# A change to a kernel

A Trainium2 kernel in raw Bass. Each change is traced through the code before it is run; then its result is given, and at the end why.

## The inputs

From the reference program:

~~~python
kernel_name = 'mk_xattn_ffn_d2_seqx_r8_f94c9b'
~~~

The reference program's inputs, by name, type and shape:

~~~text
x: float32 [128, 64, 128]
ctx_1024: float32 [128, 64, 128]
L0_xattn_Wq: float32 [128, 512]
L0_xattn_Wk: float32 [128, 512]
L0_xattn_Wv: float32 [128, 512]
L0_xattn_Wo: float32 [512, 128]
L0_xattn_bo: float32 [128]
L0_ffn_scale: float32 [128]
L0_ffn_gate_w: float32 [16, 128]
L0_ffn_gate_b: float32 [16]
L0_ffn_mlp1_w: float32 [16, 256, 128]
L0_ffn_mlp1_b: float32 [16, 256]
L0_ffn_mlp2_w: float32 [16, 128, 128]
L0_ffn_mlp2_b: float32 [16, 128]
L1_xattn_Wq: float32 [128, 128]
L1_xattn_Wk: float32 [128, 128]
L1_xattn_Wv: float32 [128, 128]
L1_xattn_Wo: float32 [128, 128]
L1_xattn_bo: float32 [128]
L1_ffn_choice: float32 [8, 128]
L1_ffn_W1: float32 [8, 128, 512]
L1_ffn_W2: float32 [8, 512, 128]
~~~

## The kernel

This version passes the check below. Parts that the changes do not touch are left out, as marked.

~~~python
from contextlib import ExitStack
import concourse.bass as bass
from concourse import mybir
F32 = mybir.dt.float32
F32R = mybir.dt.float32r
ALU = mybir.AluOpType
ACT = mybir.ActivationFunctionType
AX = mybir.AxisListType
P = 128
D = 128
SEQ = 64
TILE = 512
SUBS = TILE // P
ROWS = TILE // SEQ
H0, DH0 = 8, 64
H1, DH1 = 16, 8
E0, K0 = 16, 4
E1, K1, F1 = 8, 2, 512
C1 = F1 // P
EPS = 1e-5
ALPHA, LIMIT = 1.702, 7.0
LOW = -3.0e38
COST = dict(k0=640, v0=900, k1=880, v1=900, T=500, S0=900, PT0=500, PV0=900, gate=500, rT=900, rb=900,
            h0=640, y0=870, q1=880, S1=1800, PT1=1000, PV1=1500, oT=500, wo=900, h1=640, y1=870)
def attention_and_first_experts():
    steps = [("ctx_split", 0), ("ln_stats", 1), ("ln_apply", 1)]
    for j in range(H0):
        steps += [("k0", j), ("v0", j)]
        if j == 3:
            steps += [("T", 1)]
    for j in range(SUBS + 3):
        if 0 <= j - 2 < SUBS:
            steps += [("PT0", j - 2)]
        if j < SUBS:
            steps += [("S0", j), ("sub0", j)]
        if 0 <= j - 1 < SUBS:
            steps += [("norm0", j - 1)]
        if 0 <= j - 3 < SUBS:
            steps += [("PV0", j - 3)]
    steps += [("res0", 0), ("ln_stats", 2), ("k1", 0), ("ln_apply", 2), ("T", 2), ("gate", 0)]
    steps += [("route_a", 0), ("h0", 0), ("route_b", 0), ("h0", 1), ("route_c", 0), ("s0", 0), ("rT", 0),
              ("rb", 0)]
    for e in range(2, E0 + 3):
        if e < E0:
            steps += [("h0", e)]
        if e - 1 < E0:
            steps += [("s0", e - 1)]
        if e - 2 < E0:
            steps += [("y0", e - 2)]
        if 0 <= e - 3 < E0:
            steps += [("acc0", e - 3)]
    steps += [("ln_stats", 3), ("ln_apply", 3), ("v1", 0), ("v1", 1), ("T", 3), ("q1", 0)]
    for j in range(SUBS + 3):
        if 0 <= j - 2 < SUBS:
            steps += [("PT1", j - 2)]
        if j < SUBS:
            steps += [("S1", j), ("sub1", j)]
        if 0 <= j - 1 < SUBS:
            steps += [("norm1", j - 1)]
        if 0 <= j - 3 < SUBS:
            steps += [("PV1", j - 3)]
    steps += [("oT", 0), ("wo", 0), ("res1", 0), ("ln_stats", 4), ("ln_apply", 4), ("T", 4), ("gate", 1),
              ("route_a", 1), ("route_b", 1), ("route_c", 1)]
    return steps
def second_experts():
    steps = []
    for j in range(E1 * C1 + 2):
        if j < E1 * C1:
            steps += [("h1", j), ("s1", j)]
        if j >= 2:
            steps += [("y1", j - 2)]
            if (j - 2) % C1 == C1 - 1:
                steps += [("acc1", (j - 2) // C1)]
    return steps + [("store", 0)]
def woven(a, b, lead):
    total_a = sum(COST.get(n, 0) for n, _ in a) - lead
    total_b = sum(COST.get(n, 0) for n, _ in b)
    out, done_a, done_b, at = [], -lead, 0, 0
    for name, j in a:
        out.append(("A", name, j))
        done_a += COST.get(name, 0)
        while at < len(b) and done_b * total_a <= done_a * total_b and done_a > 0:
            out.append(("B", *b[at]))
            done_b += COST.get(b[at][0], 0)
            at += 1
    return out + [("B", *s) for s in b[at:]]
A_STEPS = attention_and_first_experts()
B_STEPS = second_experts()
WOVEN = woven(A_STEPS, B_STEPS, 4000)
def banks_of(name, j):
    if name in ("k0", "h0"):
        return [j % 2]
    if name in ("v0", "y0"):
        return [2 + j % 2]
    if name == "v1":
        return [1 + j]
    if name in ("k1", "q1", "gate", "oT"):
        return [0]
    if name in ("rT", "wo"):
        return [1]
    if name == "rb":
        return [2]
    if name == "T":
        return [4]
    if name == "S0":
        return [j % 2]
    if name == "PT0":
        return [2 + j % 2]
    if name == "S1":
        return [0, 1]
    if name == "PT1":
        return [2, 3]
    if name in ("PV0", "PV1"):
        return [4] if j == SUBS - 1 else []
    if name == "h1":
        return [5 + j % 2]
    if name == "y1":
        return [7] if j % C1 == C1 - 1 else []
    return []
ROUTE_STEPS, POOL_STEPS = 8, 9
USES = {b: [s for s in A_STEPS + B_STEPS if b in banks_of(*s)] for b in range(8)}
def use(bank, name, j, t):
    return t * len(USES[bank]) + USES[bank].index((name, j)) + 1
def xffn_kernel(nc, x, ctxT, wq0T, wk0T, wv0T, wo0, bo0, scale0, gw0T, gb0, w10T, b10, w20T, b20,
                wq1T, wk1T, wv1T, wo1T, bo1, gw1T, w11, w21, out):
    TILES = x.shape[0]
    with ExitStack() as ctx:
        def sb(name, shape, dt=F32):
            return ctx.enter_context(nc.sbuf_tensor(name, shape, dt))
        def sem(name):
            return ctx.enter_context(nc.semaphore(name))
# ... lines 132 to 139 left out
        w21_sb = sb("w21_sb", [P, E1 * C1, D])
# ... lines 141 to 144 left out
        gw0 = sb("gw0", [P, E0])
        gw1 = sb("gw1", [P, E1])
        b1c = sb("b1c", [P, E0])
        b2r = sb("b2r", [E0, D])
# ... lines 149 to 154 left out
        minus_half = sb("minus_half", [P, SUBS])
        ctx_t = sb("ctx_t", [P, TILE])
        op_hi = sb("op_hi", [P, TILE], F32R)
        op_lo = sb("op_lo", [P, TILE], F32R)
        in1_hi = sb("in1_hi", [P, TILE], F32R)
        in1_lo = sb("in1_lo", [P, TILE], F32R)
        x_in = sb("x_in", [P, SUBS, D])
        x1 = sb("x1", [P, SUBS, D])
        x3 = sb("x3", [P, SUBS, D])
        acc = sb("acc", [P, SUBS, D])
        z = sb("z", [P, SUBS, D])
        tz = sb("tz", [P, SUBS, D])
        zT = sb("zT", [P, TILE])
        kp = sb("kp", [P, H0, TILE])
        vp = sb("vp", [P, ROWS, TILE])
        Kb = sb("Kb", [P, H1, TILE])
        ex = sb("ex", [P, 2, 2 * TILE])
        pt = sb("pt", [P, 2, 2 * TILE])
        th1 = sb("th1", [P, 2, TILE])
        s1 = sb("s1", [P, 3, TILE])
        g0, th0, s0 = vp[:, 0:2, :], vp[:, 2:4, :], vp[:, 4:6, :]
        V1, qT, o1 = kp[:, 0:2, :], kp[:, 2, :], kp[:, 3, :]
        oT, kT = kp[:, 4, :], vp[:, 6, :]
        rT = vp[0:E0, 7, :]
        raw11, raw10 = Kb[:, 0:8, :], Kb[:, 8:12, :]
        st = sb("st", [P, SUBS, 6])
        mv = sb("mv", [P, SUBS, 2])
        ve = sb("ve", [P, SUBS])
        rstd = sb("rstd", [P, SUBS])
        ms = sb("ms", [P, SUBS])
        rt = sb("rt", [P, SUBS])
        mx = sb("mx", [P, 2, H1])
        sm = sb("sm", [P, 2, H1])
        ri = sb("ri", [P, 2, H1])
        gl0 = sb("gl0", [P, SUBS, E0 + 8 - K0])
        gl1 = sb("gl1", [P, SUBS, E1 + 8 - K1])
        m8 = sb("m8", [P, SUBS, 8])
        mt0 = sb("mt0", [P, SUBS, 8])
        mt1 = sb("mt1", [P, SUBS, 8])
        rep = sb("rep", [P, SUBS, E0 + 8])
        gd = sb("gd", [P, SUBS, E0])
        msk = sb("msk", [P, SUBS, E0])
        gs = sb("gs", [P, SUBS])
        gr = sb("gr", [P, SUBS])
        r0 = sb("r0", [P, SUBS, E0])
        r1 = sb("r1", [P, SUBS, E1])
        ps01 = ctx.enter_context(nc.psum_tensor("ps01", [P, 2, TILE], F32))
        ps23 = ctx.enter_context(nc.psum_tensor("ps23", [P, 2, TILE], F32))
        ps4 = ctx.enter_context(nc.psum_tensor("ps4", [P, TILE], F32))
        ps56 = ctx.enter_context(nc.psum_tensor("ps56", [P, 2, TILE], F32))
        ps7 = ctx.enter_context(nc.psum_tensor("ps7", [P, TILE], F32))
        BANK = [ps01[:, 0, :], ps01[:, 1, :], ps23[:, 0, :], ps23[:, 1, :], ps4[:, :],
                ps56[:, 0, :], ps56[:, 1, :], ps7[:, :]]
        full = [sem(f"full{b}") for b in range(8)]
        free = [sem(f"free{b}") for b in range(8)]
        loaded = {n: sem(f"loaded_{n}") for n in ("qk0", "vo0", "w1s", "w10", "w11", "small", "w20", "w21")}
        x_loaded, ctx_loaded, stored = sem("x_loaded"), sem("ctx_loaded"), sem("stored")
# ... lines 212 to 228 left out
        exp_done = sem("exp_done")
        sum_done = sem("sum_done")
        inv_done = sem("inv_done")
        prob_ready = sem("prob_ready")
        x1z_ready = sem("x1z_ready")
        route_step = sem("route_step")
        gexp_done = sem("gexp_done")
        route_ready = sem("route_ready")
# ... lines 237 to 240 left out
        SOFT = 2 * SUBS
        def at_least(eng, s, value):
            if not isinstance(value, int) or value > 0:
                eng.wait_ge(s, value)
        def wait_full(eng, b, name, j, t):
            eng.wait_ge(full[b], use(b, name, j, t))
        def wait_emptied(eng, b, name, j, t):
            at_least(eng, free[b], use(b, name, j, t))
        def wait_free(eng, b, name, j, t):
            at_least(eng, free[b], use(b, name, j, t) - 1)
        def wait_apart(eng, s, value):
            eng.wait_ge(s, value)
            eng.sem_inc(waited_apart, 1)
        def first(t):
            return isinstance(t, int) and t == 0
        def one(t):
            return slice(t, t + 1) if isinstance(t, int) else bass.ds(t, 1)
        def tiles(eng, step):
            for name, j in A_STEPS:
                step(name, j, 0)
            for part, name, j in WOVEN:
                step(name, j, 1 if part == "A" else 0)
            with eng.Fori(1, TILES - 2) as i:
                for part, name, j in WOVEN:
                    step(name, j, i + 1 if part == "A" else i)
            for part, name, j in WOVEN:
                step(name, j, TILES - 1 if part == "A" else TILES - 2)
            for name, j in B_STEPS:
                step(name, j, TILES - 1)
        block = ctx.enter_context(nc.Block())
        @block.sync
        def _(sp):
            def load_tile(t):
                sp.dma_start(ctx_t[:, :], ctxT[one(t)].rearrange("o p n -> (o p) n")).then_inc(ctx_loaded, 16)
                sp.dma_start(x_in[:, :, :], x[one(t)].rearrange("o p s d -> (o p) s d")).then_inc(x_loaded, 16)
            sp.dma_start(ex[0:DH0, 0, :], wk0T).then_inc(loaded["qk0"], 16)
            sp.dma_start(ex[0:DH0, 1, :], wq0T).then_inc(loaded["qk0"], 16)
            sp.dma_start(pt[0:DH0, 0, :], wv0T).then_inc(loaded["vo0"], 16)
            sp.dma_start(pt[0:DH0, 1, :], wo0).then_inc(loaded["vo0"], 16)
# ... lines 280 to 290 left out
            sp.dma_start(w20[:, :, :], w20T).then_inc(loaded["w20"], 16)
            sp.dma_start(w21_sb[:, :, :], w21).then_inc(loaded["w21"], 16)
            def step(name, j, t):
                if name == "k1":
# ... lines 295 to 303 left out
                elif name == "store":
                    wait_emptied(sp, 7, "y1", E1 * C1 - 1, t)
                    sp.dma_start(out[one(t)].rearrange("o p s d -> (o p) s d"), acc[:, :, :]).then_inc(stored, 16)
            tiles(sp, step)
            sp.wait_ge(stored, 16 * TILES)
        @block.tensor
        def _(pe):
            def mm3(dst, l_hi, l_lo, r_hi, r_lo):
                pe.matmul(dst, l_hi, r_lo, start=True, stop=False)
                pe.matmul(dst, l_lo, r_hi, start=False, stop=False)
                return pe.matmul(dst, l_hi, r_hi, start=False, stop=True)
# ... lines 315 to 327 left out
            def step(name, j, t):
# ... lines 329 to 336 left out
                elif name == "v0":
                    b = 2 + j % 2
                    if first(t) and j == 0:
                        pe.wait_ge(prep_a, 2)
                    wait_free(pe, b, name, j, t)
                    row = ctx_t[:, SEQ * j:SEQ * j + SEQ]
                    pe.matmul(BANK[b][0:SEQ, :], row, Cw[:, 0, :, :], start=True, stop=True)
                    pe.matmul(BANK[b][SEQ:P, :], row, Cw[:, 1, :, :], start=True, stop=True).then_inc(full[b], 1)
                elif name == "k1":
                    if first(t):
# ... lines 347 to 349 left out
                elif name == "T":
                    pe.wait_ge(z_ready, 4 * t + j)
                    wait_free(pe, 4, name, j, t)
                    src = tz if j == 2 else z
                    for s in range(SUBS):
                        mm = pe.transpose(BANK[4][:, P * s:P * s + P], src[:, s, :], ident[:, :])
                    mm.then_inc(full[4], 1)
                elif name == "S0":
                    b = j % 2
                    if j == 0:
                        wait_emptied(pe, 4, "T", 1, t)
                        wait_emptied(pe, 1, "k0", H0 - 1, t)
                    wait_free(pe, b, name, j, t)
                    for r in range(2):
                        tok = slice(P * j + SEQ * r, P * j + SEQ * r + SEQ)
                        mm = pe.matmul(BANK[b][SEQ * r:SEQ * r + SEQ, :], zT[:, tok], kp[:, :, tok],
                                       start=True, stop=True)
                    mm.then_inc(full[b], 1)
                elif name == "PT0":
                    b = 2 + j % 2
                    pe.wait_ge(prob_ready, SOFT * t + j + 1)
                    wait_free(pe, b, name, j, t)
                    for i in range(H0 // 2):
                        mm = pe.transpose(BANK[b][:, P * i:P * i + P], ex[:, j % 2, P * i:P * i + P], ident[:, :])
                    mm.then_inc(full[b], 1)
                elif name == "PV0":
                    wait_emptied(pe, 2 + j % 2, "PT0", j, t)
                    if j == 0:
                        wait_free(pe, 4, name, SUBS - 1, t)
                    for i in range(H0 // 2):
                        for r in range(2):
                            mm = pe.matmul(BANK[4][SEQ * r:SEQ * r + SEQ, P * j:P * j + P],
                                           pt[:, j % 2, P * i + SEQ * r:P * i + SEQ * r + SEQ],
                                           vp[:, 2 * j + r, P * i:P * i + P],
                                           start=(i == 0), stop=(i == H0 // 2 - 1), skip_group_check=True)
                    if j == SUBS - 1:
                        mm.then_inc(full[4], 1)
                elif name == "gate":
                    wait_emptied(pe, 4, "T", 4 if j else 2, t)
                    wait_free(pe, 0, name, j, t)
                    if first(t) and j == 0:
                        pe.wait_ge(loaded["small"], 128)
                    n = E1 if j else E0
                    for s in range(SUBS):
                        mm = pe.matmul(BANK[0][:, n * s:n * s + n], zT[:, P * s:P * s + P],
                                       gw1[:, :] if j else gw0[:, :], start=True, stop=True, skip_group_check=True)
                    mm.then_inc(full[0], 1)
                elif name == "rT":
# ... lines 398 to 427 left out
                elif name == "v1":
                    wait_free(pe, 1 + j, name, j, t)
                    if first(t) and j == 0:
                        pe.wait_ge(prep_v, 4)
                    for n in range(ROWS // 2):
                        tok = slice(SEQ * (4 * j + n), SEQ * (4 * j + n) + SEQ)
                        for r in range(2):
                            mm = pe.matmul(BANK[1 + j][SEQ * r:SEQ * r + SEQ, P * n:P * n + P], ctx_t[:, tok],
                                           wv1[:, r, :], start=True, stop=True, skip_group_check=True)
                    mm.then_inc(full[1 + j], 1)
                elif name == "q1":
                    wait_emptied(pe, 4, "T", 3, t)
                    wait_free(pe, 0, name, j, t)
                    pe.matmul(BANK[0], wq1[:, :], zT[:, :], start=True, stop=True).then_inc(full[0], 1)
                elif name == "S1":
                    if j == 0:
                        wait_emptied(pe, 0, "q1", 0, t)
                        pe.wait_ge(banded, 16 * H1 * (t + 1))
                    for b in range(2):
                        wait_free(pe, b, name, j, t)
                        for r in range(2):
                            tok = slice(P * j + SEQ * r, P * j + SEQ * r + SEQ)
                            mm = pe.matmul(BANK[b][SEQ * r:SEQ * r + SEQ, :], qT[:, tok], Kb[:, 8 * b:8 * b + 8, tok],
                                           start=True, stop=True)
                        mm.then_inc(full[b], 1)
                elif name == "PT1":
                    pe.wait_ge(prob_ready, SOFT * t + SUBS + j + 1)
                    for b in (2, 3):
                        wait_free(pe, b, name, j, t)
                        for i in range(4):
                            col = P * (4 * (b - 2) + i)
                            mm = pe.transpose(BANK[b][:, P * i:P * i + P], ex[:, j % 2, col:col + P], ident[:, :])
                        mm.then_inc(full[b], 1)
                elif name == "PV1":
                    wait_emptied(pe, 3, "PT1", j, t)
                    if j == 0:
                        wait_free(pe, 4, name, SUBS - 1, t)
                    for i in range(H1 // 2):
                        for r in range(2):
                            row = 2 * j + r
                            col = P * (row % 4) + 16 * i
                            mm = pe.matmul(BANK[4][SEQ * r:SEQ * r + SEQ, P * j + 16 * i:P * j + 16 * i + 16],
                                           pt[:, j % 2, P * i + SEQ * r:P * i + SEQ * r + SEQ],
                                           V1[:, row // 4, col:col + 16], start=True, stop=True,
                                           skip_group_check=True)
                    if j == SUBS - 1:
                        mm.then_inc(full[4], 1)
                elif name == "oT":
                    wait_emptied(pe, 4, "PV1", SUBS - 1, t)
                    wait_free(pe, 0, name, j, t)
                    for s in range(SUBS):
                        mm = pe.transpose(BANK[0][:, P * s:P * s + P], o1[:, P * s:P * s + P], ident[:, :])
                    mm.then_inc(full[0], 1)
                elif name == "wo":
# ... lines 482 to 486 left out
                    mm.then_inc(full[1], 1)
                elif name == "h1":
                    b = 5 + j % 2
                    if j == 0:
                        pe.wait_ge(split_ready, 3 * t + 3)
                    wait_free(pe, b, name, j, t)
                    mm3(BANK[b], w11_hi[:, j, :], w11_lo[:, j, :], in1_hi[:, :], in1_lo[:, :]).then_inc(full[b], 1)
                elif name == "y1":
                    c = j % C1
                    wait_emptied(pe, 5 + j % 2, "h1", j, t)
                    if c == 0:
                        wait_free(pe, 7, name, j + C1 - 1, t)
                    if first(t) and j == 0:
                        pe.wait_ge(prep_a, 4)
                    for s in range(SUBS):
                        mm = pe.matmul(BANK[7][:, P * s:P * s + P], s1[:, j % 3, P * s:P * s + P], w21_sb[:, j, :],
                                       start=(c == 0 and s == 0), stop=(c == C1 - 1), skip_group_check=True)
                    if c == C1 - 1:
                        mm.then_inc(full[7], 1)
            tiles(pe, step)
        @block.scalar
        def _(act):
            act.wait_ge(prep_products, 1)
            act.activation(A_hi[:, :, :], ps01[:, :, :].rearrange("p a (b d) -> p (a b) d", d=D), ACT.Copy,
                           scale=DH0 ** -0.5).then_inc(prep_a, 1)
            act.wait_ge(prep_products, 2)
            act.activation(Cw[:, :, :, :], ps23[:, :, :].rearrange("p a (b d) -> p a b d", d=D),
                           ACT.Copy).then_inc(prep_a, 1)
            def copy_out(b, dst, name, j, t, **how):
                wait_full(act, b, name, j, t)
                act.activation(dst, BANK[b], ACT.Copy, **how).then_inc(free[b], 1)
            def step(name, j, t):
                if name == "k0":
                    copy_out(j % 2, kp[:, j, :], name, j, t)
                elif name == "v0":
                    copy_out(2 + j % 2, vp[:, j, :], name, j, t)
                elif name == "k1":
                    copy_out(0, kT, name, j, t)
                    if first(t):
                        act.wait_ge(loaded["w20"], 16)
                        act.activation(w20[:, :, :], w20[:, :, :], ACT.Copy,
                                       scale=(LIMIT + 1.0) / 2).then_inc(prep_a, 1)
                        act.wait_ge(loaded["w21"], 16)
                        act.activation(w21_sb[:, :, :], w21_sb[:, :, :], ACT.Copy, scale=0.5).then_inc(prep_a, 1)
                elif name == "T":
                    if j == 1:
                        at_least(act, split_ready, 3 * t)
                    copy_out(4, zT[:, :], name, j, t, **({"scale": scale_c[:, 0:1]} if j == 2 else {}))
                elif name in ("sub0", "sub1"):
                    n = j % 2
                    if name == "sub0":
                        wait_emptied(act, n, "S0", j, t)
                        e = ex[:, n, 0:TILE]
                    else:
                        wait_emptied(act, 1, "S1", j, t)
                        e = ex[:, n, :]
                    act.activation(e, e, ACT.Exp).then_inc(exp_done, 1)
                elif name == "PT0":
                    copy_out(2 + j % 2, pt[:, j % 2, 0:TILE], name, j, t)
                elif name == "PT1":
                    for b in (2, 3):
                        copy_out(b, pt[:, j % 2, TILE * (b - 2):TILE * (b - 1)], name, j, t)
                elif name == "route_b":
                    n = E1 if j else E0
                    act.wait_ge(route_step, ROUTE_STEPS * (2 * t + j) + 3)
                    act.activation(gd[:, :, 0:n], gd[:, :, 0:n], ACT.Exp).then_inc(gexp_done, 1)
                elif name == "rT":
                    wait_full(act, 1, name, j, t)
                    act.activation(rT, BANK[1][0:E0, :], ACT.Copy).then_inc(free[1], 1)
                elif name == "h0":
                    wait_emptied(act, j % 2, name, j, t)
                    act.activation(th0[:, j % 2, :], g0[:, j % 2, :], ACT.Tanh, scale=ALPHA / 2)\
                       .then_inc(th0_ready, 1)
                elif name == "v1":
                    copy_out(1 + j, V1[:, j, :], name, j, t)
                elif name == "q1":
                    copy_out(0, qT, name, j, t, scale=DH1 ** -0.5)
                elif name == "PV1" and j == SUBS - 1:
                    copy_out(4, o1, name, j, t)
                elif name == "oT":
                    copy_out(0, oT, name, j, t)
                elif name == "h1":
                    wait_full(act, 5 + j % 2, name, j, t)
                    act.activation(th1[:, j % 2, :], BANK[5 + j % 2], ACT.Tanh, scale=0.5).then_inc(th1_ready, 1)
            tiles(act, step)
        @block.vector
        def _(dve):
            dve.wait_ge(prep_a, 1)
            dve.scalar_tensor_tensor(out=A_lo[:, :, :], in0=ps01[:, :, :].rearrange("p a (b d) -> p (a b) d", d=D),
                                     scalar=DH0 ** -0.5, in1=A_hi[:, :, :].bitcast(F32), op0=ALU.mult,
                                     op1=ALU.subtract).then_inc(prep_v, 1)
            def softmax_shift(b, heads, e, name, j, t, n):
                wait_full(dve, b, name, j, t)
                s = BANK[b].rearrange("p (h m) -> p h m", h=8)
                m = mx[:, j % 2, 8 * (b if heads == H1 else 0):][:, 0:8]
                dve.tensor_reduce(m, s, AX.X, ALU.max).then_inc(max_done, 1)
                dve.wait_ge(max_done, n)
                dve.tensor_tensor(e.rearrange("p (h m) -> p h m", h=8), s,
                                  m.unsqueeze(2).to_broadcast([P, 8, SEQ]), ALU.subtract).then_inc(free[b], 1)
            def step(name, j, t):
                if name == "ln_stats":
                    src = x_in if j == 1 else x1 if j < 4 else x3
                    if j == 1:
                        dve.wait_ge(x_loaded, 16 * t + 16)
                    elif j == 2:
                        wait_emptied(dve, 4, "PV0", SUBS - 1, t)
                    elif j == 3:
                        wait_emptied(dve, 3, "y0", E0 - 1, t)
                    else:
                        wait_emptied(dve, 1, "wo", 0, t)
                    for s in range(SUBS):
# ... lines 598 to 603 left out
                elif name == "ln_apply":
# ... lines 605 to 608 left out
                    for s in range(SUBS):
                        ins = dve.tensor_scalar(z[:, s, :], src[:, s, :], mv[:, s, 0:1], rstd[:, s:s + 1],
                                                ALU.subtract, ALU.mult)
                    if j == 2:
                        for s in range(SUBS):
                            ins = dve.tensor_scalar(tz[:, s, :], src[:, s, :], mv[:, s, 0:1], rt[:, s:s + 1],
                                                    ALU.subtract, ALU.mult)
                    ins.then_inc(z_ready, 1)
                    if first(t) and j == 1:
                        dve.wait_ge(loaded["w11"], 16)
                        raw = raw11.rearrange("p a (b f) -> p (a b) f", f=P)
# ... lines 620 to 624 left out
                        for r in range(2):
                            pairs = wv1[:, r, :].rearrange("p (i r d) -> p i r d", r=2, d=DH1)
                            ins = dve.memset(pairs[:, :, 1 - r, :], 0.0)
                        ins.then_inc(prep_v, 1)
                elif name == "sub0":
                    softmax_shift(j % 2, H0, ex[:, j % 2, 0:TILE], "S0", j, t, 3 * SUBS * t + j + 1)
                elif name == "sub1":
                    for b in range(2):
                        softmax_shift(b, H1, ex[:, j % 2, TILE * b:TILE * b + TILE], "S1", j, t,
                                      3 * SUBS * t + SUBS + 2 * j + b + 1)
                elif name in ("norm0", "norm1"):
                    h, k = (H0, j) if name == "norm0" else (H1, SUBS + j)
                    n = SOFT * t + k + 1
                    dve.wait_ge(exp_done, n)
                    dve.tensor_reduce(sm[:, j % 2, 0:h], ex[:, j % 2, 0:SEQ * h].rearrange("p (h m) -> p h m", h=h),
                                      AX.X, ALU.add).then_inc(sum_done, 1)
                    dve.wait_ge(sum_done, n)
                    dve.reciprocal(ri[:, j % 2, 0:h], sm[:, j % 2, 0:h]).then_inc(inv_done, 1)
                elif name == "res0":
                    wait_full(dve, 4, "PV0", SUBS - 1, t)
                    dve.wait_ge(bias_added, 2 * t + 1)
                    flat = x1[:, :, :].rearrange("p s d -> p (s d)")
                    dve.tensor_tensor(flat, BANK[4], flat, ALU.add).then_inc(free[4], 1)
                elif name == "res1":
                    wait_full(dve, 1, "wo", 0, t)
                    dve.wait_ge(bias_added, 2 * t + 2)
                    flat = x3[:, :, :].rearrange("p s d -> p (s d)")
                    dve.tensor_tensor(flat, BANK[1], flat, ALU.add).then_inc(free[1], 1)
                elif name == "rb":
                    wait_full(dve, 2, name, j, t)
                    dve.wait_ge(x1z_ready, t + 1)
                    flat = x1[:, :, :].rearrange("p s d -> p (s d)")
                    dve.tensor_tensor(flat, BANK[2], flat, ALU.add).then_inc(free[2], 1)
                elif name == "route_a":
                    n, k, gl, mt = (E1, K1, gl1, mt1) if j else (E0, K0, gl0, mt0)
                    r = ROUTE_STEPS * (2 * t + j)
                    wait_full(dve, 0, "gate", j, t)
                    got = BANK[0][:, 0:SUBS * n].rearrange("p (s e) -> p s e", s=SUBS)
                    if j:
                        dve.tensor_copy(gl[:, :, 0:n], got).then_inc(free[0], 1)
                    else:
                        dve.tensor_tensor(gl[:, :, 0:n], got, gb0_b[:, :].unsqueeze(1).to_broadcast([P, SUBS, n]),
                                          ALU.add).then_inc(free[0], 1)
                    dve.wait_ge(consts, 1)
                    wait_emptied(dve, 0, "gate", j, t)
                    for s in range(SUBS):
                        ins = dve.max(m8[:, s, :], gl[:, s, 0:n])
# ... lines 672 to 687 left out
                elif name == "route_c":
# ... lines 689 to 691 left out
                    dve.wait_ge(route_step, r + 5)
                    dve.tensor_tensor(msk[:, :, 0:n], gd[:, :, 0:n], msk[:, :, 0:n], ALU.mult).then_inc(route_step, 1)
                    if not j:
                        dve.wait_ge(route_step, r + 6)
                    dve.tensor_reduce(gs[:, :], (gd if j else msk)[:, :, 0:n], AX.X, ALU.add).then_inc(route_step, 1)
                    dve.wait_ge(route_step, r + 7)
                    dve.reciprocal(gr[:, :], gs[:, :]).then_inc(route_step, 1)
                    dve.wait_ge(route_step, r + 8)
                    dve.tensor_tensor(rr[:, :, :], msk[:, :, 0:n], gr[:, :].unsqueeze(2).to_broadcast([P, SUBS, n]),
                                      ALU.mult).then_inc(route_ready, 1)
                elif name == "h0":
                    b = j % 2
# ... lines 704 to 706 left out
                    dve.tensor_scalar(g0[:, b, :], BANK[b], b1c[:, j:j + 1], LIMIT, ALU.add,
                                      ALU.min).then_inc(free[b], 1)
                elif name == "s0":
                    if j >= 2:
                        wait_full(dve, 2 + j % 2, "y0", j - 2, t)
                    dve.wait_ge(th0_ready, E0 * t + j + 1)
                    dve.scalar_tensor_tensor(out=s0[:, j % 2, :], in0=th0[:, j % 2, :], scalar=1.0,
                                             in1=g0[:, j % 2, :], op0=ALU.add, op1=ALU.mult).then_inc(s0_ready, 1)
                elif name == "acc0":
                    b = 2 + j % 2
                    if j:
                        wait_emptied(dve, 5 - b, "y0", j - 1, t)
                    else:
                        wait_emptied(dve, 2, "rb", 0, t)
                        dve.wait_ge(route_ready, 2 * t + 1)
                    wait_full(dve, b, "y0", j, t)
                    for s in range(SUBS):
                        ins = dve.scalar_tensor_tensor(out=x1[:, s, :], in0=BANK[b][:, P * s:P * s + P],
                                                       scalar=r0[:, s, j:j + 1], in1=x1[:, s, :],
                                                       op0=ALU.mult, op1=ALU.add)
                    ins.then_inc(free[b], 1)
                elif name == "s1":
                    b = 5 + j % 2
                    dve.wait_ge(th1_ready, E1 * C1 * t + j + 1)
                    dve.scalar_tensor_tensor(out=s1[:, j % 3, :], in0=th1[:, j % 2, :], scalar=1.0, in1=BANK[b],
                                             op0=ALU.add, op1=ALU.mult).then_inc(free[b], 1)
                elif name == "acc1":
                    last = C1 * j + C1 - 1
                    if j:
                        wait_emptied(dve, 7, "y1", last - C1, t)
                    else:
                        dve.wait_ge(route_ready, 2 * t + 2)
                        at_least(dve, stored, 16 * t)
                    wait_full(dve, 7, "y1", last, t)
                    for s in range(SUBS):
                        ins = dve.scalar_tensor_tensor(out=acc[:, s, :], in0=BANK[7][:, P * s:P * s + P],
                                                       scalar=r1[:, s, j:j + 1], in1=(acc if j else x3)[:, s, :],
                                                       op0=ALU.mult, op1=ALU.add)
                    ins.then_inc(free[7], 1)
            tiles(dve, step)
        @block.gpsimd
        def _(pool):
            pool.memset(ident[:, :], 0.0)
            pool.memset(eps_c[:, :], EPS)
            pool.memset(minus_half[:, :], -0.5)
            for gl, mt, n, k in ((gl0, mt0, E0, K0), (gl1, mt1, E1, K1)):
                pool.memset(gl[:, :, n:n + 8 - k], LOW)
                pool.memset(mt[:, :, k:8], LOW)
# ... lines 755 to 758 left out
            def split(hi, lo, src, n):
                pool.sem_inc(waited_apart, 1)
                pool.tensor_copy(hi[:, :], src).then_inc(hi_done, 1)
                pool.wait_ge(hi_done, n)
                pool.tensor_tensor(lo[:, :], src, hi[:, :].bitcast(F32), ALU.subtract).then_inc(split_ready, 1)
            def step(name, j, t):
# ... lines 765 to 768 left out
                elif name == "ln_stats":
# ... lines 770 to 776 left out
                    else:
                        pool.tensor_tensor(rstd[:, :], ve[:, :], minus_half[:, :], ALU.pow).then_inc(pool_step, 1)
                        pool.wait_ge(pool_step, base + 2)
                        pool.tensor_tensor(ms[:, :], var, rstd[:, :], ALU.mult).then_inc(pool_step, 1)
                        pool.wait_ge(pool_step, base + 3)
                        pool.tensor_tensor(ms[:, :], ms[:, :], rstd[:, :], ALU.mult).then_inc(pool_step, 1)
                        pool.wait_ge(pool_step, base + 4)
                        pool.tensor_tensor(ms[:, :], ms[:, :], eps_c[:, :], ALU.add).then_inc(pool_step, 1)
                        pool.wait_ge(pool_step, base + 5)
                        pool.tensor_tensor(ms[:, :], ms[:, :], minus_half[:, :], ALU.pow).then_inc(pool_step, 1)
                        pool.wait_ge(pool_step, base + 6)
                        pool.tensor_tensor(rt[:, :], ms[:, :], rstd[:, :], ALU.mult).then_inc(rstd_ready, 1)
                    if j in (1, 3):
                        src, dst, bo = (x_in, x1, bo0_b) if j == 1 else (x1, x3, bo1_b)
                        if first(t) and j == 1:
                            pool.wait_ge(loaded["small"], 128)
                        pool.tensor_tensor(dst[:, :, :], src[:, :, :], bo[:, :].unsqueeze(1).to_broadcast([P, SUBS, D]),
                                           ALU.add).then_inc(bias_added, 1)
                    if first(t) and j == 1:
                        pool.wait_ge(loaded["w10"], 16)
                        raw = raw10.rearrange("p a (b i) -> p (a b) i", i=P)
                        pool.tensor_copy(w10_hi[:, :, :], raw).then_inc(prep_g, 1)
                        pool.wait_ge(prep_g, 1)
                        pool.tensor_tensor(w10_lo[:, :, :], raw, w10_hi[:, :, :].bitcast(F32),
                                           ALU.subtract).then_inc(prep_g, 1)
                        pool.wait_ge(prep_g, 2)
                        pool.wait_ge(prep_v, 3)
                        pool.memset(Kb[:, :, :], 0.0).then_inc(prep_g, 1)
                elif name == "ln_apply" and j == 2:
                    pool.wait_ge(z_ready, 4 * t + 2)
                    pool.tensor_tensor(x1[:, :, :], x1[:, :, :], z[:, :, :], ALU.add).then_inc(x1z_ready, 1)
                elif name == "T" and j in (2, 4):
                    wait_emptied(pool, 4, name, j, t)
                    if j == 2:
                        split(op_hi, op_lo, zT[:, :], 3 * t + 2)
                    else:
                        at_least(pool, full[6], use(6, "h1", E1 * C1 - 1, t - 1))
                        split(in1_hi, in1_lo, zT[:, :], 3 * t + 3)
                elif name in ("norm0", "norm1"):
                    h, k = (H0, j) if name == "norm0" else (H1, SUBS + j)
                    e = ex[:, j % 2, 0:SEQ * h].rearrange("p (h m) -> p h m", h=h)
                    pool.wait_ge(inv_done, SOFT * t + k + 1)
                    pool.tensor_tensor(e, e, ri[:, j % 2, 0:h].unsqueeze(2).to_broadcast([P, h, SEQ]),
                                       ALU.mult).then_inc(prob_ready, 1)
            tiles(pool, step)
_OUT = [((16, 128, 4, 128), "float32")]
def kernel(**inputs):
    import numpy as _np
    import concourse.bacc as _bacc
    from concourse import mybir as _mybir
    from concourse.bass_utils import run_bass_kernel_spmd as _run
    v = {k: _np.asarray(a) for k, a in inputs.items()}
    B, S, Dm = v["x"].shape
    T = B * S // TILE
    def heads_first(w):
        return w.T.reshape(H0, DH0, Dm).transpose(1, 0, 2).reshape(DH0, H0 * Dm)
    laid = {
        "x": v["x"].reshape(T, SUBS, P, Dm).transpose(0, 2, 1, 3),
        "ctxT": v["ctx_1024"].reshape(T, TILE, Dm).transpose(0, 2, 1),
        "wq0T": heads_first(v["L0_xattn_Wq"]),
        "wk0T": heads_first(v["L0_xattn_Wk"]),
        "wv0T": heads_first(v["L0_xattn_Wv"]),
        "wo0": v["L0_xattn_Wo"].reshape(H0, DH0, Dm).transpose(1, 0, 2).reshape(DH0, H0 * Dm),
        "bo0": v["L0_xattn_bo"].reshape(1, Dm),
        "scale0": v["L0_ffn_scale"].reshape(Dm, 1),
        "gw0T": v["L0_ffn_gate_w"].T,
        "gb0": v["L0_ffn_gate_b"].reshape(1, E0),
        "w10T": v["L0_ffn_mlp1_w"][:, ::2, :].transpose(2, 0, 1).reshape(Dm, 4, TILE),
        "b10": v["L0_ffn_mlp1_b"][:, ::2].T,
        "w20T": v["L0_ffn_mlp2_w"].transpose(2, 0, 1),
# ... lines 847 to 858 left out
    for name, a in laid.items():
        a = _np.ascontiguousarray(a)
        arrays[f"in_{name}_dram"] = a
        args.append(nc.dram_tensor(f"in_{name}_dram", a.shape, _mybir.dt.from_np(a.dtype), kind="ExternalInput").ap())
    for i, (shape, dtype) in enumerate(_OUT):
        dt = _mybir.dt.from_np(_np.dtype(dtype))
        args.append(nc.dram_tensor(f"out_{i}_dram", shape, dt, kind="ExternalOutput").ap())
# ... lines 866 to 869 left out
~~~

## The check

Each version is built for the chip and then run in the instruction-level simulator with its race detector on. The run must end, and the outputs must be finite and agree with the reference within bounds. A version can fail by a data race, a semaphore race, a deadlock, NaN or inf, wrong values, a read of memory that it has not written, or a refusal by the build. The simulator fills memory that was never written with NaN and refuses most reads of bytes that still belong to an earlier tile. The race detector takes semaphore waits and drains, with what follows from them, as order. Queue order serves between TensorE's matmuls and transposes, except in the row-tile case below; on another engine it does not order a compute instruction's write after an earlier compute instruction's read, whatever the distance. It also counts as data races, when nothing orders them, two engines on one PSUM bank and 32-partition quadrant, reads included; two matmuls from different row tiles of one tiling mode into one bank and quadrant; and two Pool instructions in which different Q7 cores both read or both write the same 16 partitions, the cores being counted from each operand's start partition. A wait on an engine's compute instruction covers its earlier compute instructions. Most reads of SBUF or PSUM bytes last written under another tensor's name are refused, padding included.

## Change 1, to the kernel above

~~~diff
--- before.py
+++ after.py
@@ -22,6 +22,8 @@
 LOW = -3.0e38
 COST = dict(k0=640, v0=900, k1=880, v1=900, T=500, S0=900, PT0=500, PV0=900, gate=500, rT=900, rb=900,
             h0=640, y0=870, q1=880, S1=1800, PT1=1000, PV1=1500, oT=500, wo=900, h1=640, y1=870)
+FILL = dict(ln_stats=2000, ln_apply=1000, T=1500, sub0=300, sub1=1000, gate=800, route_a=800, route_b=500,
+            route_c=500)
 def attention_and_first_experts():
     steps = [("ctx_split", 0), ("ln_stats", 1), ("ln_apply", 1)]
     for j in range(H0):
@@ -64,29 +66,31 @@
     return steps
 def second_experts():
     steps = []
-    for j in range(E1 * C1 + 2):
+    for j in range(E1 * C1 + 3):
         if j < E1 * C1:
-            steps += [("h1", j), ("s1", j)]
-        if j >= 2:
-            steps += [("y1", j - 2)]
-            if (j - 2) % C1 == C1 - 1:
-                steps += [("acc1", (j - 2) // C1)]
+            steps += [("h1", j)]
+        if 0 <= j - 1 < E1 * C1:
+            steps += [("s1", j - 1)]
+        if 0 <= j - 3 < E1 * C1:
+            steps += [("y1", j - 3)]
+            if (j - 3) % C1 == C1 - 1:
+                steps += [("acc1", (j - 3) // C1)]
     return steps + [("store", 0)]
-def woven(a, b, lead):
-    total_a = sum(COST.get(n, 0) for n, _ in a) - lead
-    total_b = sum(COST.get(n, 0) for n, _ in b)
-    out, done_a, done_b, at = [], -lead, 0, 0
+def woven(a, b):
+    spare = sum(COST.get(n, 0) for n, _ in b) - sum(FILL.get(n, 0) for n, _ in a)
+    share = spare / sum(COST.get(n, 0) for n, _ in a)
+    out, turn, at = [], 0.0, 0
     for name, j in a:
         out.append(("A", name, j))
-        done_a += COST.get(name, 0)
-        while at < len(b) and done_b * total_a <= done_a * total_b and done_a > 0:
+        turn += FILL.get(name, 0) + share * COST.get(name, 0)
+        while at < len(b) and (turn >= COST.get(b[at][0], 0) > 0 or (COST.get(b[at][0], 0) == 0 and turn > 0)):
             out.append(("B", *b[at]))
-            done_b += COST.get(b[at][0], 0)
+            turn -= COST.get(b[at][0], 0)
             at += 1
     return out + [("B", *s) for s in b[at:]]
 A_STEPS = attention_and_first_experts()
 B_STEPS = second_experts()
-WOVEN = woven(A_STEPS, B_STEPS, 4000)
+WOVEN = woven(A_STEPS, B_STEPS)
 def banks_of(name, j):
     if name in ("k0", "h0"):
         return [j % 2]
@@ -171,7 +175,7 @@
         ex = sb("ex", [P, 2, 2 * TILE])
         pt = sb("pt", [P, 2, 2 * TILE])
         th1 = sb("th1", [P, 2, TILE])
-        s1 = sb("s1", [P, 3, TILE])
+        s1 = sb("s1", [P, 4, TILE])
         g0, th0, s0 = vp[:, 0:2, :], vp[:, 2:4, :], vp[:, 4:6, :]
         V1, qT, o1 = kp[:, 0:2, :], kp[:, 2, :], kp[:, 3, :]
         oT, kT = kp[:, 4, :], vp[:, 6, :]
@@ -185,7 +189,8 @@
         rt = sb("rt", [P, SUBS])
         mx = sb("mx", [P, 2, H1])
         sm = sb("sm", [P, 2, H1])
-        ri = sb("ri", [P, 2, H1])
+        ri = sb("ri", [P, 2, H0])
+        ri1 = sb("ri1", [P, SUBS, H1])
         gl0 = sb("gl0", [P, SUBS, E0 + 8 - K0])
         gl1 = sb("gl1", [P, SUBS, E1 + 8 - K1])
         m8 = sb("m8", [P, SUBS, 8])
@@ -367,7 +372,7 @@
                     mm.then_inc(full[b], 1)
                 elif name == "PT0":
                     b = 2 + j % 2
-                    pe.wait_ge(prob_ready, SOFT * t + j + 1)
+                    pe.wait_ge(prob_ready, SUBS * t + j + 1)
                     wait_free(pe, b, name, j, t)
                     for i in range(H0 // 2):
                         mm = pe.transpose(BANK[b][:, P * i:P * i + P], ex[:, j % 2, P * i:P * i + P], ident[:, :])
@@ -451,7 +456,7 @@
                                            start=True, stop=True)
                         mm.then_inc(full[b], 1)
                 elif name == "PT1":
-                    pe.wait_ge(prob_ready, SOFT * t + SUBS + j + 1)
+                    pe.wait_ge(exp_done, SOFT * t + SUBS + j + 1)
                     for b in (2, 3):
                         wait_free(pe, b, name, j, t)
                         for i in range(4):
@@ -499,7 +504,7 @@
                     if first(t) and j == 0:
                         pe.wait_ge(prep_a, 4)
                     for s in range(SUBS):
-                        mm = pe.matmul(BANK[7][:, P * s:P * s + P], s1[:, j % 3, P * s:P * s + P], w21_sb[:, j, :],
+                        mm = pe.matmul(BANK[7][:, P * s:P * s + P], s1[:, j % 4, P * s:P * s + P], w21_sb[:, j, :],
                                        start=(c == 0 and s == 0), stop=(c == C1 - 1), skip_group_check=True)
                     if c == C1 - 1:
                         mm.then_inc(full[7], 1)
@@ -561,8 +566,6 @@
                     copy_out(1 + j, V1[:, j, :], name, j, t)
                 elif name == "q1":
                     copy_out(0, qT, name, j, t, scale=DH1 ** -0.5)
-                elif name == "PV1" and j == SUBS - 1:
-                    copy_out(4, o1, name, j, t)
                 elif name == "oT":
                     copy_out(0, oT, name, j, t)
                 elif name == "h1":
@@ -639,7 +642,15 @@
                     dve.tensor_reduce(sm[:, j % 2, 0:h], ex[:, j % 2, 0:SEQ * h].rearrange("p (h m) -> p h m", h=h),
                                       AX.X, ALU.add).then_inc(sum_done, 1)
                     dve.wait_ge(sum_done, n)
-                    dve.reciprocal(ri[:, j % 2, 0:h], sm[:, j % 2, 0:h]).then_inc(inv_done, 1)
+                    inv = ri[:, j % 2, :] if name == "norm0" else ri1[:, j, :]
+                    dve.reciprocal(inv, sm[:, j % 2, 0:h]).then_inc(inv_done, 1)
+                elif name == "PV1" and j == SUBS - 1:
+                    wait_full(dve, 4, name, j, t)
+                    dve.wait_ge(inv_done, SOFT * t + SOFT)
+                    dve.tensor_tensor(o1.rearrange("p (s d) -> p s d", d=DH1),
+                                      BANK[4].rearrange("p (s d) -> p s d", d=DH1),
+                                      ri1[:, :, :].rearrange("p s h -> p (s h)").unsqueeze(2)
+                                      .to_broadcast([P, SUBS * H1, DH1]), ALU.mult).then_inc(free[4], 1)
                 elif name == "res0":
                     wait_full(dve, 4, "PV0", SUBS - 1, t)
                     dve.wait_ge(bias_added, 2 * t + 1)
@@ -728,7 +739,7 @@
                 elif name == "s1":
                     b = 5 + j % 2
                     dve.wait_ge(th1_ready, E1 * C1 * t + j + 1)
-                    dve.scalar_tensor_tensor(out=s1[:, j % 3, :], in0=th1[:, j % 2, :], scalar=1.0, in1=BANK[b],
+                    dve.scalar_tensor_tensor(out=s1[:, j % 4, :], in0=th1[:, j % 2, :], scalar=1.0, in1=BANK[b],
                                              op0=ALU.add, op1=ALU.mult).then_inc(free[b], 1)
                 elif name == "acc1":
                     last = C1 * j + C1 - 1
@@ -812,11 +823,10 @@
                     else:
                         at_least(pool, full[6], use(6, "h1", E1 * C1 - 1, t - 1))
                         split(in1_hi, in1_lo, zT[:, :], 3 * t + 3)
-                elif name in ("norm0", "norm1"):
-                    h, k = (H0, j) if name == "norm0" else (H1, SUBS + j)
-                    e = ex[:, j % 2, 0:SEQ * h].rearrange("p (h m) -> p h m", h=h)
-                    pool.wait_ge(inv_done, SOFT * t + k + 1)
-                    pool.tensor_tensor(e, e, ri[:, j % 2, 0:h].unsqueeze(2).to_broadcast([P, h, SEQ]),
+                elif name == "norm0":
+                    e = ex[:, j % 2, 0:TILE].rearrange("p (h m) -> p h m", h=H0)
+                    pool.wait_ge(inv_done, SOFT * t + j + 1)
+                    pool.tensor_tensor(e, e, ri[:, j % 2, :].unsqueeze(2).to_broadcast([P, H0, SEQ]),
                                        ALU.mult).then_inc(prob_ready, 1)
             tiles(pool, step)
 _OUT = [((16, 128, 4, 128), "float32")]
~~~

### Trace

1. Hunks in order.
 - `FILL` added; it gives no-matmul steps a weight.
 - `second_experts` goes from skew 2 to skew 3: h1 j, s1 j-1, y1 j-3, acc1.
 - `woven` is rewritten as a credit scheme and loses `lead`. It moves every B step relative to the A steps of the next tile.
 - `s1` goes from 3 to 4 slots (`j % 4` in y1 and s1).
 - `ri` becomes [P,2,8]; new `ri1` is [P,4,16].
 - PT0 waits `prob_ready` at SUBS*t+j+1; PT1 waits `exp_done` at SOFT*t+SUBS+j+1.
 - The bank 4 copy of PV1 moves from ACT to a DVE multiply by `ri1`.
 - Pool keeps only norm0.

2. Counts. Only norm0 increments `prob_ready` now, 4 a tile, so tile 1, j=0 waits 5: consistent. `exp_done` still rises 8 a tile, and sub1 j is number 8t+4+j+1, which is what PT1 waits for. `inv_done` still rises 8 a tile, so SOFT*t+SOFT means all of this tile's norms.

3. Could sub1 j+2 overwrite `ex[:, j % 2]` while PE or DVE still reads it? PE: PT1 j stands before S1 j+2 in the list, and sub1 j+2 waits `full` from S1 j+2, which covers earlier PE work. DVE: norm1 j's reduce is followed by `dve.wait_ge(sum_done, n)`. Both readers are done.

4. `sm` lost the route through Pool. The reciprocal of norm1 0 reads sm[:,0]; norm1 2 writes it again. Between them sub1 2 issues a max and waits `max_done`, a later DVE instruction whose wait covers the reciprocal. That closes it. norm0's `ri` still goes through `prob_ready`, PT0 j, S0 j+2 and exp, before norm0 j+2.

5. The new PV1 multiply. `BANK[4]` as [P,64,8] is its only PSUM input; `ri1` broadcast is [P,64,8]; out is `o1` as [P,64,8]. PV1 writes column 128j+16i+.., that is 128j+8h+d, and (s h) index 16j+h matches. Query tokens are the partitions in both. `ri1` is written by the four reciprocals before, under its own name, and waited by `inv_done`. o1's old readers (S0, the previous oT) are PE work covered by `full[4]`. The rewrite of ri1 in the next tile comes after res1's wait on wo, which follows oT's wait on `free[4]`: ordered. Values are legal too, since exp follows max subtraction.

6. Bank 4's releases: T by ACT, PV0 and PV1 by DVE. Each next PE use passes `wait_free`, so the increments come one at a time. No two engines use bank 4 without order there.

7. s1 slots: s1 4 writes slot 0, read by y1 0. y1 0 stands in iteration 3, before h1 4 on PE; s1 4 waits th1 of h1 4. Ordered. h1 j waits release by s1 j-2, listed in iteration j-1: no cycle. The growth is 2048 bytes for s1 and about 192 for ri/ri1; the full total cannot be formed because lines are left out.

8. Weave numbers. B cost: 32*(640+870) = 48320. FILL over A: 8000+4000+6000+1200+4000+1600+1600+1000+1000 = 28400. A cost: 72640. spare = 19920, share ≈ 0.2742. First trip: ln_stats 1 gives 2000, so h1 0, h1 1, s1 0, h1 2, s1 1 are placed. h1 0 waits split_ready 3t+3 from the former window's T 4, so nothing is stuck at the start.

9. Does B of tile t finish before A of tile t+1 overwrites what B reads? `x3` is read by acc1 0 only, early in the window, before ln_stats 3. `in1_hi` is guarded by Pool's wait on `full[6]` for h1 31. `r1` remains: one buffer, [P,SUBS,E1], read by every acc1 as `scalar=r1[:, s, j:j + 1]`, and written by the second layer's route_c (`rr` is bound in left-out lines; the only second-layer weight buffer shown is r1, and `route_ready` at 2t+2 guards it).

10. The total credit is spare + FILL = 48320, exactly B's cost. The last costed B step, y1 31, needs all of it: `turn >= 870` after 47450 is spent. After T 4 the supply is about 45583, after gate 46520, after route_a 47320, after route_b 47820. So 48320 is reached only after `("A", "route_c", 1)`, the last A step. Whether float rounding places y1 31 there or in the `return` remainder, it and acc1 7 come after route_c of tile t+1.

11. In the old weave total_a = 68640: y1 31 came once done_a reached 67404 (after wo, 67640), and acc1 7 after gate at 68640, before route_a. So the old order read r1 in time; the new one does not.

12. Is acc1 7's read of r1 at least ordered with route_c's write? route_c ends with `tensor_tensor(rr...)...then_inc(route_ready, 1)`. acc1 7 then waits `wait_emptied(dve, 7, "y1", 27)`, an increment by acc1 6, earlier than route_c. It then waits `full[7]` from y1 31. y1 31 depends on s1 31's `free[6]`; s1 31 follows y1 28 (supply 45710), so it is placed after gate, also before route_c. Only acc1 0 waits `route_ready`. No DVE instruction with a wait stands between. The Trainium skill's Vector engine page says the pipeline drain does not make a same-engine read-after-write safe, and names just this case: a per-partition scalar read stale by the next operation. So the read and write of r1 are unordered, first met with B at tile 0 and A at tile 1.

13. Taken in the order of the steps, acc1 7 is also meant to use tile t's weights but would take tile t+1's, so expert 7's share would be wrong in tiles 0 to 14. The outputs are compared only at the end; the race detector meets the unordered r1 access during the run. Forecast: a data race on `r1` between route_c and acc1 7, with wrong values as the alternative should the detector treat DVE queue order as enough for this read.

Verdict before the run: it fails with a data race (chance of passing: 4 in 100).

### Result

The version failed with a data race.

~~~text
RaceCondition: Single-core race (core 0)
READ(r1) without proper synchronization with prior op WRITE(r1) which is DVE instruction #513, but this READ is only synchronized with DVE instructions through #512.
Prior Instruction I-5671 : DVE TensorTensor wait:S[route_step]>=32 out=[dt.float32@r1_set:[[32, 128], [1, 32]]] in=[dt.float32@msk_set:[[64, 128], [16, 4], [1, 8]], dt.float32@gr_set:[[4, 128], [1, 4], [0, 8]]] op=AluOpType.mult  update:S[route_ready]++1
Current Instruction I-5674 : DVE TensorScalarPtr wait:S[full7]>=8 out=[dt.float32@acc_set:[[512, 128], [1, 128]]] in=[dt.float32@ps7_set:[[512, 128], [1, 128]], dt.float32@r1_set+7:[[32, 128], [1, 1]], dt.float32@acc_set:[[512, 128], [1, 128]]] op0=AluOpType.mult reverse0=False op1=AluOpType.add reverse1=False apply_transpose=False is_tensor_scalar_addr=False is_scalar_tensor_tensor=True is_tensor_tensor_scan=False negate_second_output=False 
~~~

## Trying a fix

Steps 9 to 13 found this: `route_step` 32 marks tile 1's `route_c`, DVE #513; `full7` 8 and `r1_set+7` mark tile 0's `acc1` 7, covered through #512. Waiting would only expose wrong weights, so the remaining B steps must precede `("route_c", 1)`.

~~~diff
--- before.py
+++ after.py
@@ -82,4 +82,7 @@
     out, turn, at = [], 0.0, 0
     for name, j in a:
+        if (name, j) == ("route_c", 1):
+            out += [("B", *s) for s in b[at:]]
+            at = len(b)
         out.append(("A", name, j))
         turn += FILL.get(name, 0) + share * COST.get(name, 0)
~~~

`acc1` 7 now reads tile t's weights before `route_c` overwrites them; that step's own `route_step` waits cover the earlier read. Only y1 31, `acc1` 7 and the store move, and y1 31 needs s1 31, already placed, so no wait cycle appears. Counts and space stay as they were. The remaining risk is a fault in a later tile or a left-out line; a pass is likely. Chance of passing: 88 in 100.

The patched version passed the check.

The pass confirms that the r1 fault is gone; the patched version was not run on a chip. The patch cures it: `acc1` 7 now reads its own tile's weights. It gives up the placement of the last B steps behind `route_c`. "must precede" is too strong: a second `r1` slot, alternating by tile, would also keep the old weights, given room for it in SBUF.

## Why change 1 failed

A single-buffered value may be rewritten only after its last reader, and queue order on the Vector engine does not make a read-after-write safe, by the check's rule and the Vector engine page. Before the change the old weave kept `acc1` 7 after gate and ahead of route_a. A chip would be harmed: a stale scalar read, such as that page measures, would here still find tile t's weights, but reads that do see the write take the next tile's weights.

The trace in hindsight. The forecast of the trace was right, and steps 10 to 12 decided it. Recounted and correct: 28400, 72640, 48320, the supplies 45583 to 47820, 45710 for y1 28, and 67404 and 68640 in the old weave.

Step 12 has one false phrase: "Only acc1 0 waits `route_ready`". acc0 also waits it at j = 0, with `dve.wait_ge(route_ready, 2 * t + 1)`. The finding stands, since acc1 7 has no such wait. Step 1 says that `FILL` weighs no-matmul steps, but it also weighs T and gate, which run on TensorE and have a `COST`; the sums of step 8 count both. Step 1 also says that the new `woven` moves every B step relative to the A steps; y1 4 comes after S0 2 and before sub0 2 in both weaves.

Step 9 rested on left-out lines for `rr`; the message names r1 as the output. The result also settles step 13's doubt whether queue order satisfies the detector. The wrong values of step 13 were not run to the end; the patched version has no such fault.

To carry over. When a change rewrites how one tile's steps are interleaved with the next tile's, compute where the last reader of each single-buffered value lands against its next writer. A credit total that exactly equals the cost can hold the last step back until after the final step of the other list.
